# A change to a kernel

A Trainium2 kernel in raw Bass. Each change is traced through the code before it is run; then its result is given, and at the end why.

## The inputs

From the reference program:

~~~python
kernel_name = 'mk_sandwich_d2_jaxref_r8_7ec8b8'
~~~

The reference program's inputs, by name, type and shape:

~~~text
L0_attn_x: float32 [16, 256, 128]
L0_attn_in_proj_w: float32 [128, 512]
L0_attn_conv_w: float32 [256, 4]
L0_attn_conv_b: float32 [256]
L0_attn_x_proj_w: float32 [256, 40]
L0_attn_dt_proj_w: float32 [8, 256]
L0_attn_dt_proj_b: float32 [256]
L0_attn_A_log: float32 [256, 16]
L0_attn_D_param: float32 [256]
L0_attn_out_proj_w: float32 [256, 128]
L0_ffn_wq: float32 [128, 128]
L0_ffn_bq: float32 [128]
L0_ffn_wk: float32 [128, 128]
L0_ffn_bk: float32 [128]
L0_ffn_wv: float32 [128, 128]
L0_ffn_bv: float32 [128]
L0_ffn_wo: float32 [128, 128]
L0_ffn_bo: float32 [128]
L0_ffn_ln1_g: float32 [128]
L0_ffn_ln1_b: float32 [128]
L0_ffn_ln2_g: float32 [128]
L0_ffn_ln2_b: float32 [128]
L0_ffn_wr: float32 [128, 8]
L0_ffn_w1: float32 [8, 128, 512]
L0_ffn_b1: float32 [8, 512]
L0_ffn_w2: float32 [8, 512, 128]
L0_ffn_b2: float32 [8, 128]
L1_attn_W_qkv: float32 [128, 384]
L1_attn_b_qkv: float32 [384]
L1_attn_W_out: float32 [128, 128]
L1_attn_b_out: float32 [128]
L1_ffn_wqkv: float32 [2, 128, 1536]
L1_ffn_q_scale: float32 [2, 64]
L1_ffn_k_scale: float32 [2, 64]
L1_ffn_wo: float32 [2, 512, 128]
L1_ffn_ln_g: float32 [2, 128]
L1_ffn_ln_b: float32 [2, 128]
L1_ffn_w1: float32 [2, 128, 682]
L1_ffn_b1: float32 [2, 682]
L1_ffn_w2: float32 [2, 341, 128]
L1_ffn_b2: float32 [2, 128]
~~~

## The kernel

This version passes the check below. Parts that the changes do not touch are left out, as marked.

~~~python
from contextlib import ExitStack
import numpy as np
import concourse.bass as bass
from concourse import mybir
F32 = mybir.dt.float32
BF16 = mybir.dt.bfloat16
I32, U32 = mybir.dt.int32, mybir.dt.uint32
ALU = mybir.AluOpType
ACT = mybir.ActivationFunctionType
AX = mybir.AxisListType
P = 128
NB, T, C = 16, 256, 128
NTOK = NB * T
EPS = 1e-5
ROW, NOWHERE = C + 1, 1.0e6
NE, CAP, PIVOT = 8, NTOK // 4, NTOK
LIST, NPAIR, FILL = 2 * NTOK, 2 * NTOK, 8
NFILL = 2 * CAP // (P * FILL)
def at_least(eng, sem, value):
    if not isinstance(value, int) or value > 0:
        eng.wait_ge(sem, value)
class Steps:
    def __init__(self, eng, sem, per=0):
        self.eng, self.sem, self.per, self.n, self.base = eng, sem, per, 0, 0
    def turn(self, t):
        assert self.n in (0, self.per), f"{self.n} steps in a turn, {self.per} stated"
        self.base, self.n = t * self.per, 0
    def mark(self, ins):
        self.n += 1
        ins.then_inc(self.sem, 1)
    def settle(self, apart=False):
        self.eng.wait_ge(self.sem, self.base + self.n)
        if apart:
            self.eng.nop(nofuse=True)
# ... lines 35 to 38 left out
    def sb(self, name, shape, dt=F32):
        return self.ctx.enter_context(self.nc.sbuf_tensor(f"{self.tag}_{name}", shape, dt))
    def ps(self, name, shape=(P, 512), dt=F32):
        return self.ctx.enter_context(self.nc.psum_tensor(f"{self.tag}_ps_{name}", list(shape), dt))
    def sem(self, name):
        self.sems.append(self.signals.enter_context(self.nc.semaphore(f"{self.tag}_{name}")))
        return self.sems[-1]
# ... lines 46 to 52 left out
    for sem in sems:
# ... lines 54 to 60 left out
    bc = xp[:, :, 8:40]
# ... lines 62 to 128 left out
    scale = np.concatenate([base[None, :] ** power[:, None]] * 2, axis=1)
# ... lines 130 to 143 left out
        qs, ks = a["L1_ffn_q_scale"][n], a["L1_ffn_k_scale"][n]
# ... lines 145 to 163 left out
def phase_mamba(nc, w, after, signals, x_dram, x1_dram, slot_dram, y_dram, rows_dram):
# ... lines 165 to 170 stand in the diff
        m = Arena(nc, ctx, "m", signals)
        ident = m.sb("ident", [P, P])
# ... lines 173 to 175 left out
        conv_b = m.sb("conv_b", [P, H])
        xp_w = m.sb("xp_w", [P, H, 104])
        dt_w = m.sb("dt_w", [P, 256])
        dt_b = m.sb("dt_b", [P, H])
        a_neg = m.sb("a_neg", [P, H, NS])
        d_col = m.sb("d_col", [P, H])
# ... lines 182 to 195 stand in the diff
        gz = [m.sb(f"gz{i}", [P, H, GT]) for i in range(2)]
        dt = [m.sb(f"dt{i}", [P, H, SQ, T]) for i in range(2)]
        dtu = [m.sb(f"dtu{i}", [P, H, GT]) for i in range(2)]
        raw = m.sb("raw", [P, GT])
        bc = [m.sb(f"bc{i}", [96, GT], BF16) for i in range(2)]
        rest = m.sb("rest", [96, GT])
        mid = m.sb("mid", [96, GT], BF16)
        rest2 = m.sb("rest2", [96, GT])
        e_abs = m.sb("e_abs", [P, H, GT])
        above = m.sb("above", [P, H, GT])
# ... lines 206 to 212 stand in the diff
        ostat = m.sb("ostat", [P, NCH, 6])
        omv = m.sb("omv", [P, NCH, 2])
        ove = m.sb("ove", [P, NCH])
        orstd = m.sb("orstd", [P, NCH])
        onmean, shift_out = m.sb("onmean", [P, NCH]), m.sb("shift_out", [P, NCH])
# ... lines 218 to 229 stand in the diff
        var_ready, rstd_ready, xn_ready = m.sem("var_ready"), m.sem("rstd_ready"), m.sem("xn_ready")
        xT_ps, xT_sb, u_mm, u_sb, z_mm, z_sb = (m.sem(n) for n in ("xT_ps", "xT_sb", "u_mm", "u_sb", "z_mm", "z_sb"))
        bc_mm, raw_rd, rows_out = m.sem("bc_mm"), m.sem("raw_rd"), m.sem("rows_out")
        bc_hi, rest_rd, mid_rd, rest2_rd, bc_rd = (m.sem(n) for n in ("bc_hi", "rest_rd", "mid_rd", "rest2_rd", "bc_rd"))
        dt_mm, pos_rd, ln_sb, dt_rd, dtu_rd = (m.sem(n) for n in ("dt_mm", "pos_rd", "ln_sb", "dt_rd", "dtu_rd"))
        cc_mm, da_rd, bu_rd, scanned, prod_rd, y_acc = (m.sem(n) for n in ("cc_mm", "da_rd", "bu_rd", "scanned", "prod_rd", "y_acc"))
        skip_mm, yg_rd, out_mm, o_sb = m.sem("skip_mm"), m.sem("yg_rd"), m.sem("out_mm"), m.sem("o_sb")
        ovar_ready, orstd_ready, on_act, on_rd = (m.sem(n) for n in ("ovar_ready", "orstd_ready", "on_act", "on_rd"))
        void_rd, filled = m.sem("void_rd"), m.sem("filled")
        in_rstd, out_rstd = m.sem("in_rstd"), m.sem("out_rstd")
        NW = 8
        with nc.Block() as block:
            @block.sync
            def _(sp):
# ... lines 244 to 254 left out
                        sp.dma_start(yv[i - NE * NFILL], void[:, :, 0:C]).then_inc(filled, 16)
# ... lines 256 to 262 stand in the diff
                        sp.wait_ge(rows_out, 16 * (g + 1))
# ... lines 264 to 269 stand in the diff
                sp.dma_start(xt[:, 0, :, :], xv[0]).then_inc(x_in[0], 16)
                sp.dma_start(ident[:, :], w["ident"]).then_inc(id_in, 16)
# ... lines 272 to 282 left out
                for g in range(NG):
# ... lines 284 to 289 stand in the diff
                        after.load(sp)
# ... lines 291 to 293 left out
                    store(g)
# ... lines 295 to 310 stand in the diff
                    n = g * NS + s
                    i = NP * g + s // 2
                    if s == 0:
                        pool.wait_ge(dtu_rd, g + 1)
                    if s % 2 == 0:
                        pool.wait_ge(brow_in[i % RING], 16 * (i // RING + 1))
# ... lines 317 to 334 stand in the diff
            @block.tensor
            def _(pe):
                def transposes(g):
                    pe.wait_ge(xn_ready, g + 1)
                    at_least(pe, o_sb, g - 2)
                    at_least(pe, z_sb, 2 * g)
                    for c in range(NCH):
# ... lines 342 to 348 stand in the diff
                            pe.wait_ge(u_sb, 2 * g + 1)
                    for k in taps:
                        last = pe.matmul(bank2, conv_w[:, k, j * P:(j + 1) * P], xnT[:, :, k:k + T],
                                         start=(k == 0), stop=(k == KC - 1))
# ... lines 353 to 359 stand in the diff
                        pe.wait_ge(z_sb, 2 * g + 1)
                    pe.matmul(bank2, in_w[:, (j + 2) * P:(j + 3) * P], xnT[:, :, KC - 1:KC - 1 + T],
                              start=True, stop=True).then_inc(z_mm, 1)
                def project(g, p):
                    pe.wait_ge(u_sb, 2 * g + 2)
                    for h in range(H):
                        last = pe.matmul(pr[0:104, :], xp_w[:, h, :], u[p][:, h, :], start=(h == 0), stop=(h == 1))
                    last.then_inc(bc_mm, 1)
                def step_size(g, h, bank):
                    if h == 0:
# ... lines 370 to 394 stand in the diff
                        pe.wait_ge(z_sb, 2 * g + 6)
                    at_least(pe, o_sb, g)
                    for c in range(NCH):
                        for h in range(H):
                            last = pe.matmul(pr[:, c * P:(c + 1) * P], yg[:, h, c * P:(c + 1) * P], out_w[:, h, :],
# ... lines 400 to 450 stand in the diff
            @block.scalar
            def _(act):
                own = Steps(act, act_step, per=3)
# ... lines 454 to 464 stand in the diff
                    at_least(act, z_mm, 2 * g)
                    nc.scalar.copy(xnT[:, :, KC - 1:], pr[:, :].rearrange("p (q t) -> p q t", q=SQ)).then_inc(xT_sb, 1)
                def silu(g, p, j, bank):
# ... lines 468 to 479 stand in the diff
                    at_least(act, rest_rd, g)
                    at_least(act, rows_out, 16 * g)
# ... lines 482 to 492 stand in the diff
                    nc.scalar.copy(bc[p][64:96, :], rest2[64:96, :]).then_inc(bc_rd, 1)
                def softplus_linear(g, h, bank):
# ... lines 495 to 504 stand in the diff
                    own.settle()
                    nc.scalar.activation(lnp[:, :, :], e_abs[:, :, :], ACT.Ln, bias=1.0).then_inc(ln_sb, 1)
                def decay(g, p, s):
                    n = g * NS + s
                    if s == 0:
                        act.wait_ge(dt_rd, 2 * g + 2)
# ... lines 511 to 515 left out
                def copy_out(g):
                    act.wait_ge(out_mm, g + 1)
                    at_least(act, on_act, g)
                    nc.scalar.copy(osb[:, :, :].rearrange("p c n -> p (c n)"), pr[:, :]).then_inc(o_sb, 1)
# ... lines 520 to 526 left out
                def body(g, p):
                    q = 1 - p
                    kept = osb[:, :, :].rearrange("p c n -> p (c n)")
                    for s in range(NS):
                        if s + AHEAD < NS:
                            decay(g, p, s + AHEAD)
                        elif g + 1 < NG:
                            decay(g + 1, q, s + AHEAD - NS)
# ... lines 535 to 572 stand in the diff
                            if s == 9:
                                post_norm(g - 1, kept)
                pre_norm(0)
# ... lines 576 to 604 stand in the diff
                for i in range(2):
                    dve.memset(da[i][:, :, :, 0:1], 0.0)
                def weights():
                    dve.wait_ge(conv_in, 32)
                    for k in range(KC):
                        ins = dve.tensor_tensor(conv_w[:, k, :], in_w[:, 0:256], convb[:, :, k], ALU.mult)
# ... lines 611 to 616 left out
                    dve.tensor_scalar(a_neg[:, :, :], a_neg[:, :, :], -1.0, None, ALU.mult).then_inc(w_ready, 1)
# ... lines 618 to 671 stand in the diff
                    for c in range(NCH):
                        post_own.mark(dve.bn_stats(ostat[:, c, :], src[:, c * P:(c + 1) * P]))
                    post_own.settle(apart=True)
                    for c in range(NCH):
                        post_own.mark(dve.bn_aggr(omv[:, c, :], ostat[:, c, :]))
                    post_own.settle()
                    at_least(dve, orstd_ready, g)
                    dve.tensor_scalar(onmean[:, :], omv[:, :, 0], -1.0, None, ALU.mult)
                    dve.tensor_scalar(ove[:, :], omv[:, :, 1], EPS, None, ALU.add).then_inc(ovar_ready, 1)
                def post_add(g):
                    dve.wait_ge(on_act, g + 1)
                    dve.tensor_tensor(xo[g], on[:, :, :], xt[:, g, :, :], ALU.add).then_inc(on_rd, 1)
                def body(g, p):
                    kept = osb[:, :, :].rearrange("p c n -> p (c n)")
                    for s in range(NS):
# ... lines 687 to 722 stand in the diff
                post_stats(NG - 1, pr)
# ... lines 724 to 744 left out
        self.ident = tile("ident", [P, P], "ident")
# ... lines 746 to 758 left out
        self.xt = flat[:, 1024:1024 + (NB + 2) * C].rearrange("p (k c) -> p k c", c=C)
# ... lines 760 to 781 left out
def phase_attention(nc, t, experts, old, signals, w, xa_dram, qk_dram, slot_dram):
    NH, HD, G, J, HP = 16, 8, 4, 4, 32
    NCH = T // P
# ... lines 785 to 788 left out
        ident, wq, wk, bq, bk, wv, wo, bv, bo, wr = t.ident, t.wq, t.wk, t.bq, t.bk, t.wv, t.wo, t.bv, t.bo, t.wr
        g1, b1, g2, b2 = t.g1, t.b1, t.g2, t.b2
        upto, ones, token_id, expert_id, pivot = t.upto, t.ones, t.token_id, t.expert_id, t.pivot
        mhalf = m.sb("mhalf", [P, NCH])
        xn, best, which, row, begin, begin_i = t.xn, t.best, t.which, t.row, t.begin, t.begin_i
        x1_out, xa_out, placed = t.x1_out, t.xa_out, t.placed
        stat, mv = m.sb("stat", [P, NCH, 6]), m.sb("mv", [P, NCH, 2])
        ve, rstd = m.sb("ve", [P, NCH]), m.sb("rstd", [P, NCH])
# ... lines 797 to 818 left out
        mask, before, place = (m.sb(n, [P, NCH, 2, NE]) for n in ("mask", "before", "place"))
# ... lines 820 to 1000 left out
                def project(b):
                    pe.wait_ge(o2_sb, b + 1)
                    for c in range(NCH):
                        last = pe.matmul(flat[1][:, c * P:(c + 1) * P], oT2[:, c * P:(c + 1) * P], wo[:, :],
                                         start=True, stop=True)
                    last.then_inc(wo_mm, 1)
# ... lines 1007 to 1403 left out
    NG, GT, NCH = 8, 512, 4
# ... lines 1405 to 1415 left out
        ident, expert_id, pivot, ln_g, ln_b = t.ident, t.expert_id, t.pivot, t.g2, t.b2
        best, which, row, begin, begin_i = t.best, t.which, t.row, t.begin, t.begin_i
        mhalf = m.sb("mhalf", [P, NCH])
# ... lines 1419 to 1431 left out
        stat = m.sb("stat", [P, NCH, 6])
        mv = [m.sb(f"mv{i}", [P, NCH, 2]) for i in range(2)]
        ve, rstd, shift = ([m.sb(f"{n}{i}", [P, NCH]) for i in range(2)] for n in ("ve", "rstd", "shift"))
        h_ps = [m.ps(f"h{f}") for f in range(NF)]
        y_ps = [m.ps(f"y{i}") for i in range(2)]
        in_ps, back_ps = m.ps("in"), m.ps("back")
        x_in = m.sem("x_in")
# ... lines 1439 to 1666 left out
                def turn(g):
                    dve.wait_ge(rstd_rd, g + 1)
                    at_least(dve, rn_rd, g - 1)
                    dve.scalar_tensor_tensor(shift[g % 2][:, :], mv[g % 2][:, :, 0], -1.0, rstd[g % 2][:, :], ALU.mult,
                                             ALU.mult).then_inc(shift_rd, 1)
# ... lines 1672 to 1689 left out
    NG, SQ, NCH = NB // 2, 2, 4
# ... lines 1691 to 1693 left out
        ident, off, wqkv, bqk, bv = resident.ident, resident.off, resident.wqkv, resident.bqk, resident.win_bv
        bo = resident.win_bo
        wx, wx_in = m.sb("wx", [P, 4, 512]), m.sem("wx_in")
        mhalf = m.sb("mhalf", [P, 6])
        xt, x_in = resident.xt, resident.win_in
        stat, mv = m.sb("stat", [P, 6, 6]), m.sb("mv", [P, 6, 2])
        ve, rstd, sh = (m.sb(n, [P, 6]) for n in ("ve", "rstd", "sh"))
# ... lines 1701 to 1707 left out
        sc, at, aT = (m.sb(n, [P, 4 * SQ * 2, WIN]) for n in ("sc", "at", "aT"))
        on, oT = m.sb("on", [P, SQ * NWIN, WIN]), [m.sb(f"oT{i}", [P, 4, SQ * NWIN, HD]) for i in range(2)]
# ... lines 1710 to 1714 left out
        xo = [m.sb(f"xo{i}", [P, NCH, C]) for i in range(2)]
# ... lines 1716 to 1719 left out
        o_ps, y_ps = m.ps("o"), m.ps("y")
# ... lines 1721 to 1727 left out
        ri_rd, on_rd, oT_rd, y_mm, y_rd = (m.sem(n) for n in ("ri_rd", "on_rd", "oT_rd", "y_mm", "y_rd"))
# ... lines 1729 to 1831 left out
                def project(g):
                    pe.wait_ge(oT_rd, g + 1)
                    at_least(pe, y_rd, g)
                    if g == 0:
                        pe.wait_ge(wx_in, 16)
                    for h in range(4):
                        last = pe.matmul(y_ps[:, :], oT[g % 2][:, h, :, :].rearrange("p k d -> p (k d)"), wx[:, h, :], start=(h == 0), stop=(h == 3))
                    last.then_inc(y_mm, 1)
# ... lines 1840 to 1950 left out
                def turn(g):
                    dve.wait_ge(ex_rd, g + 1)
                    at_least(dve, pv_mm, g)
                    dve.transpose(aT[:, :, :], at[:, :, :]).then_inc(aT_rd, 1)
                    at_least(dve, on_rd, g)
                    dve.tensor_reduce(rs[:, :], at[:, :, :], AX.X, ALU.add).then_inc(rs_rd, 1)
                    dve.wait_ge(rs_rd, g + 1)
                    dve.reciprocal(ri[:, :, :, :], rs[:, :].rearrange("p (i s l) -> p s i l", i=4, s=SQ)).then_inc(ri_rd, 1)
# ... lines 1959 to 2029 left out
        self.ident, self.identb = m.sb("ident", [P, P]), m.sb("identb", [P, P], BF16)
# ... lines 2031 to 2052 left out
        for sem, dst, src in ((self.r_in[g % 2], self.r, r_dram), (self.x3_in, self.x3, x3_dram)):
            rows_ = src[4 * g * P:4 * (g + 1) * P, :].rearrange("(b c p) n -> p b c n", c=2, p=P)
            sp.dma_start(dst[:, 2 * g:2 * g + 2, :, :], rows_).then_inc(sem, 16)
def phase_local(nc, t, old, r_dram, x3_dram, out_dram):
    NH, HD, NP, NCH = 8, 64, 4, 2
    INNER = NH * HD
    U, Q, K = NCH * NP, 0, 1
    NG, FC, GT, NF, HC = 8, 4, 512, 3, C // 2
    ov = out_dram.rearrange("(g c p) n -> g p c n", c=FC, p=P)
    ident, identb, mask, R = t.ident, t.identb, t.mask, t.r
    def group(x, g):
        return x[:, 2 * g:2 * g + 2, :, :].rearrange("p b c n -> p (b c) n")
    with ExitStack() as ctx:
        m = Arena(nc, ctx, "l")
        mhalf = m.sb("mhalf", [P, NH])
# ... lines 2068 to 2073 left out
        c1, c2 = ([m.sb(f"{n}{i}", [P, NH, HD]) for i in range(2)] for n in ("c1", "c2"))
# ... lines 2075 to 2084 left out
        stat, mv = m.sb("stat", [P, FC, 6]), m.sb("mv", [P, FC, 2])
        ve, rstd = m.sb("ve", [P, FC]), m.sb("rstd", [P, FC])
# ... lines 2087 to 2093 left out
        on = m.sb("on", [P, FC, C])
# ... lines 2095 to 2102 left out
        at = [AttentionSignals(m, n) for n in range(2)]
# ... lines 2104 to 2113 left out
        with nc.Block() as block:
# ... lines 2115 to 2203 left out
                def project(n, b, c, x):
                    l, i = at[n], NCH * b + c
                    if c == 0 and x == (K if b == 0 else Q):
                        pe.wait_ge(l.hT_sb, 2 * (b + 1))
                    at_least(pe, l.xT_sb[x], (x + 1) * i)
                    pe.matmul(qk_ps[:, x, :], hT[:, c * P:(c + 1) * P], t.wqkv[n][:, x * INNER:(x + 1) * INNER],
                              start=True, stop=True).then_inc(l.x_mm[x], 1)
# ... lines 2211 to 2538 left out
            def _(dve):
                dve.memset(mhalf[:, :], -0.5)
                def scale_tables(n):
                    for c in range(NCH):
                        ins = dve.tensor_tensor(t.tab[n][:, c, :, :, :], t.tab[n][:, c, :, :, :], t.scale_row[n][:, :, :, :], ALU.mult)
# ... lines 2544 to 2729 left out
def build_program(nc, w, out):
    def scratch(name, shape, dt=F32):
        return nc.dram_tensor(name, shape, dt, kind="Internal").ap()
# ... lines 2733 to 2739 stand in the diff
        old = phase_mamba(nc, w, resident, stages[0], w["L0_attn_x"].rearrange("b t c -> (b t) c"), x1, slots, ys,
# ... lines 2741 to 2770 left out
~~~

## The check

Each version is built for the chip and then run in the instruction-level simulator with its race detector on. The run must end, and the outputs must be finite and agree with the reference within bounds. A version can fail by a data race, a semaphore race, a deadlock, NaN or inf, wrong values, a read of memory that it has not written, or a refusal by the build. The simulator fills memory that was never written with NaN and refuses most reads of bytes that still belong to an earlier tile.

## Change 1, to the kernel above

~~~diff
--- before.py
+++ after.py
@@ -165,6 +165,9 @@
     NG, GT, NCH, SQ = 8, 512, 4, 2
     NS, H, KC = 16, 2, 4
     AHEAD, NP, RING = 2, NS // 2, 4
+    BY_POOL = (2, 6, 9)
+    BY_DVE = tuple(s for s in range(NS) if s not in BY_POOL)
+    ND, NK = len(BY_DVE), len(BY_POOL)
     xv = x_dram.rearrange("(g c p) n -> g p c n", c=NCH, p=P)
     ov = x1_dram.rearrange("(g c p) n -> g p c n", c=NCH, p=P)
     with ExitStack() as ctx:
@@ -182,14 +185,12 @@
         d_diag = m.sb("d_diag", [P, H, P])
         out_w = m.sb("out_w", [P, H, C])
         sel = m.sb("sel", [96, 32, P], BF16)
-        mhalf = m.sb("mhalf", [P, NCH])
+        mhalf = m.sb("mhalf", [P, NG * NCH])
         xt = m.sb("xt", [P, NG, NCH, C])
         void = m.sb("void", [P, FILL, ROW])
-        stat = m.sb("stat", [P, NCH, 6])
-        mv = m.sb("mv", [P, NCH, 2])
-        ve = m.sb("ve", [P, NCH])
-        rstd = m.sb("rstd", [P, NCH])
-        nmean, shift_in = m.sb("nmean", [P, NCH]), m.sb("shift_in", [P, NCH])
+        stat = m.sb("stat", [P, NG * NCH, 6])
+        mv = m.sb("mv", [P, NG * NCH, 2])
+        ve, rstd, nmean, shift_in = (m.sb(n, [P, NG * NCH]) for n in ("ve", "rstd", "nmean", "shift_in"))
         xn = m.sb("xn", [P, NCH, C])
         xnT = m.sb("xnT", [P, SQ, T + KC - 1])
         u = [m.sb(f"u{i}", [P, H, GT]) for i in range(2)]
@@ -206,7 +207,9 @@
         lnp = m.sb("lnp", [P, H, GT])
         brow = [m.sb(f"brow{i}", [P, 2, GT]) for i in range(RING)]
         bu = [m.sb(f"bu{i}", [P, H, GT]) for i in range(4)]
-        hs = [m.sb(f"hs{i}", [P, H, GT]) for i in range(2)]
+        hs = [m.sb(f"hs{i}", [P, H, GT]) for i in range(4)]
+        crow = [m.sb(f"crow{i}", [P, GT]) for i in range(2)]
+        prodk = m.sb("prodk", [P, H, GT])
         prod = [m.sb(f"prod{i}", [P, H, GT]) for i in range(2)]
         yg = m.sb("yg", [P, H, GT])
         osb = m.sb("osb", [P, NCH, C])
@@ -218,12 +221,14 @@
         on = m.sb("on", [P, NCH, C])
         xo = [after.xn[:, NCH * g:NCH * (g + 1), :] for g in range(NG)]
         da = [m.ps(f"da{i}", (P, H, SQ, T)) for i in range(2)]
-        y_ps = [m.ps(f"y_ps{h}") for h in range(H)]
+        y_ps = m.ps("y_ps", (P, H, GT))
         c_ps, pr = m.ps("c_ps"), m.ps("pr")
         w_in, id_in, conv_in = m.sem("w_in"), m.sem("id_in"), m.sem("conv_in")
         conv_rd, mhalf_rd = m.sem("conv_rd"), m.sem("mhalf_rd")
         x_in = [m.sem(f"x_in{i}") for i in range(2)]
         brow_in = [m.sem(f"brow_in{i}") for i in range(RING)]
+        crow_in = [m.sem(f"crow_in{i}") for i in range(2)]
+        prodk_rd, yk_acc = m.sem("prodk_rd"), m.sem("yk_acc")
         x1_out = after.x1_out
         pre_step, post_step, act_step = m.sem("pre_step"), m.sem("post_step"), m.sem("act_step")
         w_ready, a_exp = m.sem("w_ready"), m.sem("a_exp")
@@ -256,7 +261,8 @@
                 def keep_rows(g):
                     sp.wait_ge(raw_rd, g + 1)
                     at_least(sp, bu_rd, NS * (g - 1))
-                    sp.dma_start(rows_dram[g % 2], raw[0:NS, :]).then_inc(rows_out, 16)
+                    at_least(sp, prodk_rd, NK * (g - 1))
+                    sp.dma_start(rows_dram[g % 2], raw[0:2 * NS, :]).then_inc(rows_out, 16)
                 def spread_rows(g, k):
                     i = NP * g + k
                     if k == 0:
@@ -264,6 +270,11 @@
                     at_least(sp, bu_rd, 2 * (i - RING + 1))
                     sp.dma_start(brow[i % RING][:, :, :],
                                  rows_dram[g % 2][2 * k:2 * k + 2, :].partition_broadcast(P)).then_inc(brow_in[i % RING], 16)
+                def spread_c(g, s):
+                    j = NK * g + BY_POOL.index(s)
+                    at_least(sp, prodk_rd, j - 1)
+                    sp.dma_start(crow[j % 2][:, :],
+                                 rows_dram[g % 2][NS + s:NS + s + 1, :].partition_broadcast(P)).then_inc(crow_in[j % 2], 16)
                 def store(g):
                     sp.wait_ge(on_rd, g + 1)
                     sp.dma_start(ov[g], xo[g]).then_inc(x1_out[g % 2], 16)
@@ -284,6 +295,9 @@
                     keep_rows(g)
                     for k in range(NP):
                         spread_rows(g, k)
+                        for s in (2 * k, 2 * k + 1):
+                            if s in BY_POOL:
+                                spread_c(g, s)
                         if g > 0 and k % 2 == 1:
                             fill(4 * (g - 1) + k // 2) if 4 * (g - 1) + k // 2 < NE * NFILL + NPAIR // (P * FILL) else None
                     if g == 0:
@@ -295,16 +309,16 @@
                 sp.wait_ge(filled, 16 * (NE * NFILL + NPAIR // (P * FILL)))
             @block.gpsimd
             def _(pool):
-                def pre_rstd(g):
-                    pool.wait_ge(var_ready, g + 1)
-                    at_least(pool, xn_ready, g)
-                    nc.gpsimd.tensor_tensor(rstd[:, :], ve[:, :], mhalf[:, :], ALU.pow).then_inc(in_rstd, 1)
-                    pool.wait_ge(in_rstd, g + 1)
-                    nc.gpsimd.tensor_tensor(shift_in[:, :], nmean[:, :], rstd[:, :], ALU.mult).then_inc(rstd_ready, 1)
+                def pre_rstd(i, a, b):
+                    ks = slice(a * NCH, b * NCH)
+                    pool.wait_ge(var_ready, i + 1)
+                    nc.gpsimd.tensor_tensor(rstd[:, ks], ve[:, ks], mhalf[:, ks], ALU.pow).then_inc(in_rstd, 1)
+                    pool.wait_ge(in_rstd, i + 1)
+                    nc.gpsimd.tensor_tensor(shift_in[:, ks], nmean[:, ks], rstd[:, ks], ALU.mult).then_inc(rstd_ready, 1)
                 def post_rstd(g):
                     pool.wait_ge(ovar_ready, g + 1)
                     at_least(pool, on_act, g)
-                    nc.gpsimd.tensor_tensor(orstd[:, :], ove[:, :], mhalf[:, :], ALU.pow).then_inc(out_rstd, 1)
+                    nc.gpsimd.tensor_tensor(orstd[:, :], ove[:, :], mhalf[:, 0:NCH], ALU.pow).then_inc(out_rstd, 1)
                     pool.wait_ge(out_rstd, g + 1)
                     nc.gpsimd.tensor_tensor(shift_out[:, :], onmean[:, :], orstd[:, :], ALU.mult).then_inc(orstd_ready, 1)
                 def drive(g, p, s):
@@ -317,18 +331,56 @@
                     at_least(pool, scanned, n - 3)
                     b2 = brow[i % RING][:, s % 2, :].unsqueeze(1).to_broadcast([P, H, GT])
                     nc.gpsimd.tensor_tensor(bu[s % 4][:, :, :], dtu[p][:, :, :], b2, ALU.mult).then_inc(bu_rd, 1)
+                def times_c(g, s):
+                    n, j = g * NS + s, NK * g + BY_POOL.index(s)
+                    pool.wait_ge(crow_in[j % 2], 16 * (j // 2 + 1))
+                    pool.wait_ge(scanned, n + 1)
+                    at_least(pool, yk_acc, j)
+                    c2 = crow[j % 2][:, :].unsqueeze(1).to_broadcast([P, H, GT])
+                    nc.gpsimd.tensor_tensor(prodk[:, :, :], hs[s % 4][:, :, :], c2, ALU.mult).then_inc(prodk_rd, 1)
+                def split(g, p):
+                    pool.wait_ge(bc_hi, g + 1)
+                    nc.gpsimd.tensor_tensor(rest[:, :], raw[0:96, :], bc[p][:, :], ALU.subtract).then_inc(rest_rd, 1)
+                def split_low(g):
+                    pool.wait_ge(mid_rd, g + 1)
+                    at_least(pool, bc_rd, g)
+                    nc.gpsimd.tensor_tensor(rest2[:, :], rest[:, :], mid[:, :], ALU.subtract).then_inc(rest2_rd, 1)
+                def step_input(g, p):
+                    pool.wait_ge(dt_rd, 2 * g + 2)
+                    pool.wait_ge(u_sb, 2 * g + 2)
+                    nc.gpsimd.tensor_tensor(dtu[p][:, :, :], dt[p][:, :, :, :].rearrange("p h q t -> p h (q t)"),
+                                            u[p][:, :, :], ALU.mult).then_inc(dtu_rd, 1)
+                def post_add(g):
+                    pool.wait_ge(on_act, g + 1)
+                    nc.gpsimd.tensor_tensor(xo[g], on[:, :, :], xt[:, g, :, :], ALU.add).then_inc(on_rd, 1)
                 def body(g, p):
+                    q, last = 1 - p, g + 1 == NG
                     for s in range(NS):
                         drive(g, p, s)
+                        if s >= 4 and s - 4 in BY_POOL:
+                            times_c(g, s - 4)
                         if g > 1 and s == 4:
                             post_rstd(g - 2)
-                        if g == NG - 1 and s == 10:
-                            post_rstd(g - 1)
-                        if g + 2 < NG and s == 14:
-                            pre_rstd(g + 2)
+                        if g > 1 and s == 8:
+                            post_add(g - 2)
+                        if not last:
+                            if s == 12:
+                                split(g + 1, q)
+                            if s == 14:
+                                split_low(g + 1)
+                            if s == 15:
+                                step_input(g + 1, q)
+                        else:
+                            if s == 10:
+                                post_rstd(g - 1)
+                            if s == 15:
+                                post_add(g - 1)
                 pool.wait_ge(mhalf_rd, 1)
-                pre_rstd(0)
-                pre_rstd(1)
+                pre_rstd(0, 0, 1)
+                pre_rstd(1, 1, 2)
+                pre_rstd(2, 2, NG)
+                split(0, 0)
+                split_low(0)
                 for g in range(NG):
                     body(g, g % 2)
                 post_rstd(NG - 1)
@@ -342,7 +394,7 @@
                         last = pe.transpose(pr[:, c * P:(c + 1) * P], xn[:, c, :], ident[:, :])
                     last.then_inc(xT_ps, 1)
                 def conv(g, j, taps, bank):
-                    bank2 = bank[:, :].rearrange("p (q t) -> p q t", q=SQ)
+                    bank2 = bank.rearrange("p (q t) -> p q t", q=SQ)
                     if 0 in taps:
                         pe.wait_ge(xT_sb, g + 1)
                         if j == 1 and g > 0:
@@ -353,7 +405,7 @@
                     if KC - 1 in taps:
                         last.then_inc(u_mm, 1)
                 def gate_in(g, j, bank):
-                    bank2 = bank[:, :].rearrange("p (q t) -> p q t", q=SQ)
+                    bank2 = bank.rearrange("p (q t) -> p q t", q=SQ)
                     if j == 0:
                         pe.wait_ge(pos_rd, 2 * g + 2)
                     elif g > 0:
@@ -370,25 +422,31 @@
                         pe.wait_ge(raw_rd, g + 1)
                     elif g > 0:
                         pe.wait_ge(pos_rd, 2 * g + 1)
-                    pe.matmul(bank[:, :], dt_w[96:104, h * P:(h + 1) * P], raw[96:104, :],
+                    pe.matmul(bank, dt_w[96:104, h * P:(h + 1) * P], raw[96:104, :],
                               start=True, stop=True).then_inc(dt_mm, 1)
                 def c_row(g, p, s):
-                    n = g * NS + s
-                    if s == 0:
+                    d = ND * g + BY_DVE.index(s)
+                    if s == BY_DVE[0]:
                         pe.wait_ge(bc_rd, g + 1)
-                    at_least(pe, prod_rd, n)
+                    at_least(pe, prod_rd, d)
                     pe.matmul(c_ps[:, :], sel[:, NS + s, :], bc[p][:, :], start=True, stop=True).then_inc(cc_mm, 1)
                 def add_skip(g, p):
+                    pe.wait_ge(z_sb, 2)
                     at_least(pe, yg_rd, g)
                     for h in range(H):
-                        last = pe.matmul(y_ps[h][:, :], d_diag[:, h, :], u[p][:, h, :], start=True, stop=False)
+                        last = pe.matmul(y_ps[:, h, :], d_diag[:, h, :], u[p][:, h, :], start=True, stop=False)
                     last.then_inc(skip_mm, 1)
                 def add_state(g, s):
-                    n = g * NS + s
-                    pe.wait_ge(prod_rd, n + 1)
+                    d = ND * g + BY_DVE.index(s)
+                    pe.wait_ge(prod_rd, d + 1)
                     for h in range(H):
-                        last = pe.matmul(y_ps[h][:, :], ident[:, :], prod[s % 2][:, h, :], start=False, stop=(s == NS - 1))
+                        last = pe.matmul(y_ps[:, h, :], ident[:, :], prod[d % 2][:, h, :], start=False, stop=(s == NS - 1))
                     last.then_inc(y_acc, 1)
+                def add_pool_state(g, s):
+                    pe.wait_ge(prodk_rd, NK * g + BY_POOL.index(s) + 1)
+                    for h in range(H):
+                        last = pe.matmul(y_ps[:, h, :], ident[:, :], prodk[:, h, :], start=False, stop=False)
+                    last.then_inc(yk_acc, 1)
                 def out_proj(g):
                     pe.wait_ge(yg_rd, g + 1)
                     if g < NG - 2:
@@ -400,51 +458,53 @@
                                              start=(h == 0), stop=(h == 1))
                     last.then_inc(out_mm, 1)
                 def body(g, p):
+                    q = 1 - p
                     add_skip(g, p)
-                    for s in range(NS):
-                        if s + 1 < NS:
-                            c_row(g, p, s + 1)
+                    for i, s in enumerate(BY_DVE):
+                        pe.wait_ge(prod_rd, ND * g + i + 1)
+                        if i + 1 < ND:
+                            c_row(g, p, BY_DVE[i + 1])
                         elif g + 1 < NG:
-                            c_row(g + 1, 1 - p, 0)
-                        add_state(g, s)
+                            c_row(g + 1, q, BY_DVE[0])
                         if g + 1 < NG:
                             if s == 0:
                                 transposes(g + 1)
                             if s == 1:
-                                conv(g + 1, 0, (0, 1), pr)
-                            if s == 2:
-                                conv(g + 1, 0, (2, 3), pr)
+                                conv(g + 1, 0, range(KC), pr[:, :])
                             if s == 3:
-                                conv(g + 1, 1, (0, 1), pr)
+                                conv(g + 1, 1, (0, 1), pr[:, :])
                             if s == 4:
-                                conv(g + 1, 1, (2, 3), pr)
+                                conv(g + 1, 1, (2, 3), pr[:, :])
                             if s == 5:
-                                project(g + 1, 1 - p)
-                            if s == 6:
-                                step_size(g + 1, 0, pr)
+                                project(g + 1, q)
                             if s == 7:
-                                step_size(g + 1, 1, pr)
+                                step_size(g + 1, 0, pr[:, :])
                             if s == 8:
-                                gate_in(g + 1, 0, pr)
+                                step_size(g + 1, 1, pr[:, :])
                             if s == 10:
-                                gate_in(g + 1, 1, pr)
-                            if s == 12 and g > 0:
+                                gate_in(g + 1, 0, pr[:, :])
+                            if s == 12:
+                                gate_in(g + 1, 1, pr[:, :])
+                            if s == 14 and g > 0:
                                 out_proj(g - 1)
                         elif s == 1:
                             out_proj(g - 1)
+                        add_state(g, s)
+                        for k in BY_POOL:
+                            if s == min(d for d in BY_DVE if d > k + 1):
+                                add_pool_state(g, k)
                 pe.wait_ge(id_in, 16)
                 transposes(0)
                 pe.wait_ge(conv_rd, 1)
-                conv(0, 0, range(KC), y_ps[0])
-                conv(0, 1, range(KC), y_ps[1])
+                conv(0, 0, range(KC), y_ps[:, 0, :])
+                conv(0, 1, range(KC), y_ps[:, 1, :])
                 pe.wait_ge(w_ready, 1)
                 project(0, 0)
-                step_size(0, 0, y_ps[0])
-                step_size(0, 1, y_ps[1])
-                gate_in(0, 0, pr)
-                gate_in(0, 1, c_ps)
-                pe.wait_ge(z_sb, 2)
-                c_row(0, 0, 0)
+                step_size(0, 0, y_ps[:, 0, :])
+                step_size(0, 1, y_ps[:, 1, :])
+                c_row(0, 0, BY_DVE[0])
+                gate_in(0, 0, y_ps[:, 0, :])
+                gate_in(0, 1, y_ps[:, 1, :])
                 for g in range(NG):
                     body(g, g % 2)
                 out_proj(NG - 1)
@@ -454,11 +514,12 @@
                 def exp_and_log():
                     nc.scalar.preload_act_table_set("natural_log_exp_and_others")
                 def pre_norm(g):
-                    act.wait_ge(rstd_ready, g + 1)
+                    act.wait_ge(rstd_ready, min(g, 2) + 1)
                     at_least(act, xT_ps, g)
                     for c in range(NCH):
+                        k = NCH * g + c
                         last = nc.scalar.activation(xn[:, c, :], xt[:, g, c, :], ACT.Identity,
-                                                    bias=shift_in[:, c:c + 1], scale=rstd[:, c:c + 1])
+                                                    bias=shift_in[:, k:k + 1], scale=rstd[:, k:k + 1])
                     last.then_inc(xn_ready, 1)
                 def copy_xT(g):
                     act.wait_ge(xT_ps, g + 1)
@@ -468,12 +529,12 @@
                     act.wait_ge(u_mm, 2 * g + j + 1)
                     if j == 0:
                         at_least(act, skip_mm, g - 1)
-                    nc.scalar.activation(u[p][:, j, :], bank[:, :], ACT.Silu, bias=conv_b[:, j:j + 1]).then_inc(u_sb, 1)
+                    nc.scalar.activation(u[p][:, j, :], bank, ACT.Silu, bias=conv_b[:, j:j + 1]).then_inc(u_sb, 1)
                 def silu_gate(g, p, j, bank):
                     act.wait_ge(z_mm, 2 * g + j + 1)
                     if j == 0:
                         at_least(act, yg_rd, g - 1)
-                    nc.scalar.activation(gz[p][:, j, :], bank[:, :], ACT.Silu).then_inc(z_sb, 1)
+                    nc.scalar.activation(gz[p][:, j, :], bank, ACT.Silu).then_inc(z_sb, 1)
                 def keep_raw(g, p):
                     act.wait_ge(bc_mm, g + 1)
                     at_least(act, dt_mm, 2 * g)
@@ -482,11 +543,11 @@
                     nc.scalar.copy(raw[0:104, :], pr[0:104, :]).then_inc(raw_rd, 1)
                 def bc_high(g, p):
                     act.wait_ge(raw_rd, g + 1)
-                    at_least(act, cc_mm, NS * (g - 1))
+                    at_least(act, cc_mm, ND * (g - 1))
                     nc.scalar.copy(bc[p][:, :], raw[0:96, :]).then_inc(bc_hi, 1)
                 def bc_mid(g, p):
                     act.wait_ge(rest_rd, g + 1)
-                    nc.scalar.copy(mid[64:96, :], rest[64:96, :]).then_inc(mid_rd, 1)
+                    nc.scalar.copy(mid[:, :], rest[:, :]).then_inc(mid_rd, 1)
                     nc.scalar.copy(bc[p][32:64, :], rest[32:64, :])
                 def bc_low(g, p):
                     act.wait_ge(rest2_rd, g + 1)
@@ -495,10 +556,10 @@
                     if h == 0:
                         own.turn(g)
                     act.wait_ge(dt_mm, 2 * g + h + 1)
-                    own.mark(nc.scalar.activation(e_abs[:, h, :], bank[:, :], ACT.Abs, bias=dt_b[:, h:h + 1]))
+                    own.mark(nc.scalar.activation(e_abs[:, h, :], bank, ACT.Abs, bias=dt_b[:, h:h + 1]))
                     if h == 0:
                         at_least(act, dt_rd, 2 * g)
-                    nc.scalar.activation(above[:, h, :], bank[:, :], ACT.Relu, bias=dt_b[:, h:h + 1]).then_inc(pos_rd, 1)
+                    nc.scalar.activation(above[:, h, :], bank, ACT.Relu, bias=dt_b[:, h:h + 1]).then_inc(pos_rd, 1)
                 def softplus_log(g):
                     own.settle()
                     own.mark(nc.scalar.activation(e_abs[:, :, :], e_abs[:, :, :], ACT.Exp, scale=-1.0))
@@ -535,38 +596,41 @@
                         if s == 3 and g > 1:
                             post_norm(g - 2, kept)
                         if g + 1 < NG:
-                            if s == 2:
+                            if s == 0 and g == 0:
+                                silu_gate(0, 0, 0, y_ps[:, 0, :])
+                                silu_gate(0, 0, 1, y_ps[:, 1, :])
+                                exp_and_log()
+                            if s == 1:
                                 copy_xT(g + 1)
                             if s == 4:
-                                silu(g + 1, q, 0, pr)
+                                silu(g + 1, q, 0, pr[:, :])
+                                exp_and_log()
+                            if s == 5:
+                                silu(g + 1, q, 1, pr[:, :])
                                 exp_and_log()
                             if s == 6:
-                                silu(g + 1, q, 1, pr)
-                                exp_and_log()
+                                keep_raw(g + 1, q)
                             if s == 7:
-                                keep_raw(g + 1, q)
                                 bc_high(g + 1, q)
                             if s == 8:
-                                softplus_linear(g + 1, 0, pr)
+                                softplus_linear(g + 1, 0, pr[:, :])
                             if s == 9:
-                                softplus_linear(g + 1, 1, pr)
+                                bc_mid(g + 1, q)
+                                softplus_linear(g + 1, 1, pr[:, :])
                             if s == 10:
                                 softplus_log(g + 1)
                             if s == 11:
-                                silu_gate(g + 1, q, 0, pr)
+                                silu_gate(g + 1, q, 0, pr[:, :])
                                 exp_and_log()
                             if s == 12:
-                                bc_mid(g + 1, q)
+                                bc_low(g + 1, q)
                             if s == 13:
-                                silu_gate(g + 1, q, 1, pr)
+                                silu_gate(g + 1, q, 1, pr[:, :])
                                 exp_and_log()
-                            if s == 14:
-                                bc_low(g + 1, q)
-                            if s == 15:
-                                if g > 0:
-                                    copy_out(g - 1)
-                                if g + 2 < NG:
-                                    pre_norm(g + 2)
+                            if s == 14 and g + 2 < NG:
+                                pre_norm(g + 2)
+                            if s == 15 and g > 0:
+                                copy_out(g - 1)
                         else:
                             if s == 3:
                                 copy_out(g - 1)
@@ -576,29 +640,26 @@
                 copy_xT(0)
                 act.wait_ge(w_in, 16 * NW)
                 nc.scalar.activation(a_neg[:, :, :], a_neg[:, :, :], ACT.Exp).then_inc(a_exp, 1)
-                silu(0, 0, 0, y_ps[0])
-                silu(0, 0, 1, y_ps[1])
+                silu(0, 0, 0, y_ps[:, 0, :])
+                pre_norm(1)
+                silu(0, 0, 1, y_ps[:, 1, :])
                 exp_and_log()
                 keep_raw(0, 0)
+                bc_high(0, 0)
                 for h in range(H):
-                    softplus_linear(0, h, y_ps[h])
+                    softplus_linear(0, h, y_ps[:, h, :])
                 softplus_log(0)
-                bc_high(0, 0)
                 bc_mid(0, 0)
                 act.wait_ge(w_ready, 1)
                 decay(0, 0, 0)
                 bc_low(0, 0)
                 decay(0, 0, 1)
-                silu_gate(0, 0, 0, pr)
-                silu_gate(0, 0, 1, c_ps)
-                exp_and_log()
-                pre_norm(1)
                 for g in range(NG):
                     body(g, g % 2)
                 post_norm(NG - 1, pr)
             @block.vector
             def _(dve):
-                pre_own = Steps(dve, pre_step, per=2 * NCH)
+                pre_own = Steps(dve, pre_step)
                 post_own = Steps(dve, post_step, per=2 * NCH)
                 dve.memset(mhalf[:, :], -0.5).then_inc(mhalf_rd, 1)
                 dve.memset(xnT[:, :, 0:KC - 1], 0.0)
@@ -618,54 +679,51 @@
                     dve.wait_ge(w_ready, 1)
                     dve.memset(void[:, :, 0:C], 0.0)
                     dve.memset(void[:, :, C:ROW], NOWHERE).then_inc(void_rd, 1)
-                def pre_stats(g, p, n):
-                    pre_own.turn(g)
-                    dve.wait_ge(x_in[p], n)
-                    for c in range(NCH):
-                        pre_own.mark(dve.bn_stats(stat[:, c, :], xt[:, g, c, :]))
+                def pre_stats(a, b):
+                    ks = slice(a * NCH, b * NCH)
+                    for g in range(a, b):
+                        dve.wait_ge(x_in[g % 2], 16 * (g // 2 + 1))
+                        for c in range(NCH):
+                            pre_own.mark(dve.bn_stats(stat[:, NCH * g + c, :], xt[:, g, c, :]))
                     pre_own.settle(apart=True)
-                    for c in range(NCH):
-                        pre_own.mark(dve.bn_aggr(mv[:, c, :], stat[:, c, :]))
+                    for k in range(a * NCH, b * NCH):
+                        pre_own.mark(dve.bn_aggr(mv[:, k, :], stat[:, k, :]))
                     pre_own.settle()
-                    at_least(dve, rstd_ready, g)
-                    dve.tensor_scalar(nmean[:, :], mv[:, :, 0], -1.0, None, ALU.mult)
-                    dve.tensor_scalar(ve[:, :], mv[:, :, 1], EPS, None, ALU.add).then_inc(var_ready, 1)
-                def split(g, p):
-                    dve.wait_ge(bc_hi, g + 1)
-                    dve.tensor_tensor(rest[:, :], raw[0:96, :], bc[p][:, :], ALU.subtract).then_inc(rest_rd, 1)
-                def split_low(g):
-                    dve.wait_ge(mid_rd, g + 1)
-                    at_least(dve, bc_rd, g)
-                    dve.tensor_tensor(rest2[64:96, :], rest[64:96, :], mid[64:96, :], ALU.subtract).then_inc(rest2_rd, 1)
+                    dve.tensor_scalar(nmean[:, ks], mv[:, ks, 0], -1.0, None, ALU.mult)
+                    dve.tensor_scalar(ve[:, ks], mv[:, ks, 1], EPS, None, ALU.add).then_inc(var_ready, 1)
                 def step_size(g, p):
                     dve.wait_ge(ln_sb, g + 1)
                     at_least(dve, da_rd, NS * (g - 1))
+                    at_least(dve, dtu_rd, g - 1)
                     dve.tensor_tensor(dt[p][:, :, :, :].rearrange("p h q t -> p h (q t)"), above[:, :, :], lnp[:, :, :],
                                       ALU.add).then_inc(dt_rd, 2)
+                def step_input(g, p):
                     dve.wait_ge(dt_rd, 2 * g + 2)
-                    at_least(dve, bu_rd, NS * (g - 1))
                     dve.tensor_tensor(dtu[p][:, :, :], dt[p][:, :, :, :].rearrange("p h q t -> p h (q t)"),
                                       u[p][:, :, :], ALU.mult).then_inc(dtu_rd, 1)
                 def scan(g, p, s):
                     n = g * NS + s
                     dve.wait_ge(da_rd, n + 1)
                     dve.wait_ge(bu_rd, n + 1)
-                    at_least(dve, prod_rd, n - 1)
-                    dve.tensor_tensor_scan(hs[s % 2][:, :, :].rearrange("p h t -> p (h t)"),
+                    if n >= 4 and (n - 4) % NS in BY_POOL:
+                        dve.wait_ge(prodk_rd, NK * ((n - 4) // NS) + BY_POOL.index((n - 4) % NS) + 1)
+                    elif n >= 4:
+                        dve.wait_ge(prod_rd, ND * ((n - 4) // NS) + BY_DVE.index((n - 4) % NS) + 1)
+                    dve.tensor_tensor_scan(hs[s % 4][:, :, :].rearrange("p h t -> p (h t)"),
                                            da[s % 2][:, :, :, :].rearrange("p h q t -> p (h q t)"),
                                            bu[s % 4][:, :, :].rearrange("p h t -> p (h t)"), 0.0, ALU.mult, ALU.add).then_inc(scanned, 1)
                 def times_c(g, s):
-                    n = g * NS + s
-                    dve.wait_ge(cc_mm, n + 1)
+                    n, d = g * NS + s, ND * g + BY_DVE.index(s)
+                    dve.wait_ge(cc_mm, d + 1)
                     dve.wait_ge(scanned, n + 1)
-                    at_least(dve, y_acc, n - 1)
+                    at_least(dve, y_acc, d - 1)
                     c2 = c_ps[:, :].unsqueeze(1).to_broadcast([P, H, GT])
-                    dve.tensor_tensor(prod[s % 2][:, :, :], hs[s % 2][:, :, :], c2, ALU.mult).then_inc(prod_rd, 1)
+                    dve.tensor_tensor(prod[d % 2][:, :, :], hs[s % 4][:, :, :], c2, ALU.mult).then_inc(prod_rd, 1)
                 def gate(g, p):
-                    dve.wait_ge(y_acc, NS * (g + 1))
+                    dve.wait_ge(y_acc, ND * (g + 1))
+                    dve.wait_ge(yk_acc, NK * (g + 1))
                     at_least(dve, out_mm, g)
-                    dve.tensor_tensor(yg[:, 0, :], y_ps[0][:, :], gz[p][:, 0, :], ALU.mult)
-                    dve.tensor_tensor(yg[:, 1, :], y_ps[1][:, :], gz[p][:, 1, :], ALU.mult).then_inc(yg_rd, 1)
+                    dve.tensor_tensor(yg[:, :, :], y_ps[:, :, :], gz[p][:, :, :], ALU.mult).then_inc(yg_rd, 1)
                 def post_stats(g, src):
                     post_own.turn(g)
                     dve.wait_ge(o_sb if g < NG - 1 else out_mm, g + 1)
@@ -687,36 +745,25 @@
                         scan(g, p, s)
                         if s == 1 and g > 0:
                             gate(g - 1, 1 - p)
-                        if s > 0:
+                        if s > 0 and s - 1 in BY_DVE:
                             times_c(g, s - 1)
-                        elif g > 0:
+                        elif s == 0 and g > 0:
                             times_c(g - 1, NS - 1)
-                        if s == 0 and g > 1:
+                        if s == 1 and g > 1:
                             post_stats(g - 2, kept)
-                        if s == 5 and g > 1:
-                            post_add(g - 2)
                         if g + 1 < NG:
-                            if s == 8:
-                                split(g + 1, 1 - p)
-                            if s == 9 and g + 2 < NG:
-                                pre_stats(g + 2, p, 8 * (g + 2 - p) + 16)
-                            if s == 11:
+                            if s == 12:
                                 step_size(g + 1, 1 - p)
-                            if s == 13:
-                                split_low(g + 1)
-                        else:
-                            if s == 5:
-                                post_stats(g - 1, kept)
-                            if s == 11:
-                                post_add(g - 1)
+                        elif s == 5:
+                            post_stats(g - 1, kept)
                     if g == NG - 1:
                         times_c(g, NS - 1)
-                pre_stats(0, 0, 16)
+                pre_stats(0, 1)
                 weights()
-                pre_stats(1, 1, 16)
+                pre_stats(1, 2)
+                pre_stats(2, NG)
                 step_size(0, 0)
-                split(0, 0)
-                split_low(0)
+                step_input(0, 0)
                 for g in range(NG):
                     body(g, g % 2)
                 gate(NG - 1, 1)
@@ -2733,7 +2780,7 @@
     x1, xa, x2, x3, r0 = (scratch(n, (NTOK, C)) for n in ("x1", "xa", "x2", "x3", "r0"))
     slots, ys = scratch("slots", (NE * LIST, ROW)), scratch("ys", (NPAIR, C))
     qk = [scratch(f"qk{i}", (P, 2 * T)) for i in range(2)]
-    state_rows = [scratch(f"state_rows{i}", (16, 512)) for i in range(2)]
+    state_rows = [scratch(f"state_rows{i}", (32, 512)) for i in range(2)]
     kept, *stages = (ExitStack() for _ in range(5))
     with ExitStack() as ctx:
         resident = Resident(nc, ctx, kept, stages[3], w)
~~~

### Trace

1. The hunks in order.
- Constants: `BY_POOL = (2, 6, 9)`, ND = 13, NK = 3.
- `mhalf`, `stat`, `mv`, `ve`, `rstd`, `nmean`, `shift_in` grow to 32 columns.
- `hs` ring 2 → 4; new `crow[2]`, `prodk`.
- `y_ps` becomes one two-bank tensor; new `crow_in`, `prodk_rd`, `yk_acc`.
- SP: `keep_rows` stores 32 rows; new `spread_c`.
- Pool: batched `pre_rstd`; gains `times_c`, `split`, `split_low`, `step_input`, `post_add`.
- PE: counts in ND; new `add_pool_state`; group 0 gates go into `y_ps`; `add_skip` waits on `z_sb`.
- ACT: steps reslotted; `mid` written whole; group 0 `silu_gate` moved into `body`.
- DVE: batched `pre_stats`; `step_input` split off; new `scan` waits.
- `state_rows` becomes (32, 512).

2. Space and operands. SBUF grows by 8 KiB (`hs`) + 4 (`crow`) + 4 (`prodk`) + about 1.4 KiB per partition. The total cannot be formed, since `Resident` is left out. PSUM holds 4 + 2 + 1 + 1 = 8 banks. The Trainium skill, PSUM — Partial Sum Buffer, bars GpSimd from PSUM; every new Pool operand (`hs`, `crow`, `raw`, `bc`, `mid`, `dt`, `u`, `on`, `xt` among them) is in SBUF. `gate` has one PSUM input.

3. Batched statistics. `pre_own` has base 0 and n keeps rising (4, 8, 12, 16, 40, 64), matching the marks. `x_in[1]` is waited at 16, 32, 48, 64 for g = 1, 3, 5, 7, the same values as the old `8 * (g + 2 - p) + 16`. The loads behind these counts are left out. `pre_norm(2)` waits `rstd_ready >= 3`, which is the third `pre_rstd`, covering columns 8 to 31. The slices are disjoint.

4. Group 0 gates into `y_ps`. Can `gate_in(0, 1, y_ps[:, 1, :])` overwrite the bank while ACT reads it? `gate_in(0, 0)` waits `pos_rd >= 2`, raised by the Relu of h = 1, the last read of both banks. `add_skip(0)` then waits `z_sb >= 2`, raised by the two `silu_gate(0, ...)` at ACT s = 0. Those follow `decay(0, 0, 2)`, which should need scan 0; scan 0 needs `da_rd >= 1` and `bu_rd >= 1`, both obtainable without PE's `body`. No cycle.

5. Bank `pr` at g = 0. `transposes(1)` waits `z_sb >= 2`, which comes after `keep_raw(0)` has read `pr`. `conv(1, 0)` waits `xT_sb >= 2`, `conv(1, 1)` waits `u_sb >= 3`, `project` `u_sb >= 4`, `step_size` `raw_rd`, then `pos_rd`. `gate_in(1, 0)` waits `pos_rd >= 4`, `gate_in(1, 1)` `z_sb >= 3`. At g = 1, `out_proj(0)` waits `z_sb >= 6`, raised at ACT s = 13. `transposes(3)` waits `o_sb >= 1`, from `copy_out(0)` at ACT body 1, s = 15. The last reader is named each time.

6. `crow` and `prodk`. j = 0, 1, 2 for g = 0. `spread_c` with j = 2 waits `prodk_rd >= 1`, which frees slot 0. `crow_in[0]` is waited at 16, then 32, with one DMA in flight. `times_c` j waits `yk_acc >= j`. `keep_rows(2)` waits `prodk_rd >= 3`, so the reads of `rows_dram[0]` have landed. `raw[16:32]` is written by `keep_raw`'s copy of 104 rows.

7. Deadlock around the Pool product. Pool runs `times_c(g, k)` after `drive(k + 4)`, which needs `scanned >= k + 2`. `scan(k + 4)` waits for that product. `add_pool_state` sits after `add_state` at s = 4, 8, 11.
- k = 2: PE blocks after `add_state(4)`. DVE's `times_c(4)` follows `scan(5)`, with `c_row(4)` issued at PE s = 3. Pool's `drive(6)` needs only `scanned >= 4`, and the product follows. `c_row(5)` precedes `add_state(4)`.
- k = 9: Pool needs `split(g + 1)` at s = 12, which needs `bc_hi` from ACT s = 7 and `project` at PE s = 5, both earlier. `drive(13)` needs scan 10. PE waits after s = 11, and ACT s = 11 needs `gate_in(.., 0)` from PE s = 10, already issued.
- SP: `spread_c(g, 9)` waits for the product of state 6, at Pool s = 10, which needs `brow` pair 5, issued after pair 4. State 9 belongs to k = 4, and `spread_c(g, 9)` with j = 2 waits `prodk_rd >= 1`, the product of state 2 at Pool s = 6, not state 6. That needs pair 3 only, so the suspicion closes. `spread_c(g, 6)` at k = 3 waits for the previous group's state 9.

8. Ring `hs` and `prod`. `scan(6)` waits `prodk_rd >= 1`; `scan(7)` waits `prod_rd >= 3` (state 3, index 2), issued after `scan(4)`. `scan(16)` waits for state 12, index 9, count 10. `prod[d % 2]` is reused under `y_acc >= d - 1`. `gate` waits for both accumulation counts, and `times_c(g, 0)` follows `gate(g - 1)` in DVE order.

9. Group boundary. Pool s = 15 runs `step_input(g + 1)` after `dt_rd`, from DVE s = 12, which needs `ln_sb` from ACT s = 10. ACT s = 9 runs `bc_mid`, which waits `rest_rd >= g + 2`, raised by `split` at Pool s = 12. Can Pool reach s = 12 while ACT stands at s = 9? `drive(12)` waits `scanned >= n - 3`, a count of 9, so scans 0 to 8. ACT at s = 9 has issued `decay` up to 11, so scan 8 can run. Pool's `times_c(6)` needs `yk_acc >= 1`, from PE s = 4. DVE before `scan(8)` runs `times_c(5)` after `scan(6)` and nothing of state 6. All of it is reachable. PE s = 10 waits `pos_rd`, raised right after `bc_mid`, and `decay(12)` follows. ACT s = 12 `bc_low` needs `split_low` at Pool s = 14. That needs `drive(14)`, so scans to 10, and `times_c(9)` with `yk_acc >= 2` from PE s = 8. DVE's `times_c(8)` needs `c_row(8)`, issued at PE s = 7. This resolves as well.

10. Removed and moved waits. `at_least(dve, bu_rd, ...)` guarded `dtu[p]`. Pool's own drives of group g − 2 read it, and later drives waited `scanned`, which waited `bu_rd`, so the order holds transitively. `dt[p]` gains `dtu_rd >= g - 1`. `u[p]` is overwritten at ACT s = 4 after decays that waited on scans, which followed `dtu_rd`. `mid` is rewritten by `bc_mid(g + 1)`; earlier, `bc_low(g)` waited `rest2_rd`. `rest` is rewritten by `split(g + 1)` after `bc_hi`, which follows `keep_raw` and `bc_low(g)` on ACT. The copy into `bc[32:64]` carries no increment and is covered by `bc_rd` of the later ACT copy. `split_low` reads `rest` through `rest_rd` then `mid_rd`.

11. `bc[q]` against `c_row`. `cc_mm >= ND * (g - 1)` keeps the earlier form; for group 2 it is 13, all rows of group 0. `c_ps` is reused under `prod_rd >= d`.

12. Output path. `post_stats(g - 2)` at DVE s = 1 needs `o_sb` from the previous body. ACT s = 3 `post_norm` needs `post_rstd` at Pool s = 4, which needs scan 0 only. `copy_out` waits `on_act`, which follows those statistics. `post_norm`'s wait on `on_rd` is left out; `post_add` at Pool s = 8 precedes the next `post_norm`. In the last body `post_norm(6)` at ACT s = 9 needs Pool s = 10, so scans to 6, and `post_stats(6)` at DVE s = 5 needs `copy_out(6)` at ACT s = 3, from `out_proj` at PE s = 1. Reachable.

13. Weighing. No certain fault was found. The riskiest new accesses are the `y_ps` reuse at group 0, closed by `pe.wait_ge(z_sb, 2)`, and `prodk`, closed by `yk_acc >= j`. The open risk is SBUF space after about 17 KiB of growth. A pass is forecast.

Verdict before the run: it passes the check (chance of passing: 62 in 100).

### Result

The version passed the check.

## Why change 1 passed

A near version failed with a data race:

~~~text
RaceCondition: Serialization hazard (Pool instruction with Q7 core 0 reading SBUF partitions 64-79 then Pool instruction with Q7 core 4 reading SBUF partitions 64-79): the earlier instruction is Pool instruction #13 and engine Pool is only synchronized with Pool instructions through #12 when the current instruction issues; two Q7 cores both reading, or both writing, the same 16 SBUF partitions at the same time can corrupt data and hang the Pool engine (seen on trn2 hardware). Make the Pool engine wait for the earlier instruction's completion before it issues the current one.
Earlier instruction:
[cut]
~~~

From that version to this one:

~~~diff
--- before.py
+++ after.py
@@ -345,5 +345,5 @@
                     pool.wait_ge(mid_rd, g + 1)
                     at_least(pool, bc_rd, g)
-                    nc.gpsimd.tensor_tensor(rest2[64:96, :], rest[64:96, :], mid[64:96, :], ALU.subtract).then_inc(rest2_rd, 1)
+                    nc.gpsimd.tensor_tensor(rest2[:, :], rest[:, :], mid[:, :], ALU.subtract).then_inc(rest2_rd, 1)
                 def step_input(g, p):
                     pool.wait_ge(dt_rd, 2 * g + 2)
@@ -548,5 +548,5 @@
                 def bc_mid(g, p):
                     act.wait_ge(rest_rd, g + 1)
-                    nc.scalar.copy(mid[64:96, :], rest[64:96, :]).then_inc(mid_rd, 1)
+                    nc.scalar.copy(mid[:, :], rest[:, :]).then_inc(mid_rd, 1)
                     nc.scalar.copy(bc[p][32:64, :], rest[32:64, :])
                 def bc_low(g, p):
~~~

The riskiest place is `split_low`, which moved from DVE to Pool. The message states the deciding rule: two Q7 cores both reading, or both writing, the same 16 SBUF partitions at once can corrupt data and hang Pool on trn2. Cores are counted from the operand's start partition.

The near version kept `rest2[64:96, :], rest[64:96, :], mid[64:96, :]`, so core 0 read partitions 64-79. The next Pool instruction read them through core 4, as a start-0 operand does. The message text shown does not name the pair, but `split_low` is the only printed Pool instruction there with operands that start at partition 64. The prologue fits: `split_low(0)` directly follows `split(0, 0)`, whose completion Pool has seen through `rest_rd` and `mid_rd`, and `drive(0, 0, 0)` comes next. This matches synchronization through #12 with #13 still open. The printed lines make `split_low(0)` the eighth Pool compute instruction, so the number 13 itself cannot be recounted from them. Drives wait only on `dtu_rd`, `brow_in` and `scanned`, none raised by `split_low`. In the original kernel the same slices ran on DVE, where no Q7 cores are involved.

The passing version uses `rest2[:, :], rest[:, :], mid[:, :]`, so every printed Pool operand starts at partition 0 and partitions 64-79 always belong to core 4. That wider read needs `mid[0:64]` written, which `nc.scalar.copy(mid[:, :], rest[:, :])` does before raising `mid_rd`. The Trainium skill, GPSIMD Engine Reference, warns that consecutive Pool instructions are no barrier between cores. The chip: not run.

The trace in hindsight. The forecast was right, but for incomplete reasons: step 2 checked Pool operands only against PSUM, and no step examined their start partitions, so the widened `split_low` and `mid` were never tied to the core hazard. Steps 4 to 11 closed the bank, ring and deadlock risks.

Step 7, "`spread_c(g, 9)` waits for the product of state 6", is false and was corrected in place: j = 2 waits `prodk_rd >= 1`, state 2. Step 7 also counts the wait of `drive` one too high three times: `at_least(pool, scanned, n - 3)` gives `scanned >= k + 1` for `drive(k + 4)`, 3 for `drive(6)`, and a count of 10, scans 0 to 9, for `drive(13)`. The true waits are weaker, so the conclusion stands. Step 12, "needs scan 0 only", holds for `drive(4)` alone: `post_rstd` also waits `ovar_ready`, which `post_stats` raises at DVE s = 1, after `scan(1)`.

Steps 3, 4 (`decay` on scans), 10 (same) and 12 (`post_norm` on `on_rd`) rested on left-out lines. The result settles the SBUF space doubt of step 13.

To carry over. When an instruction on a partition slice moves from DVE to Pool, check its start partition against neighbouring Pool instructions: where two operands overlap in partitions and both are read, or both written, different starts put different Q7 cores on the same 16 partitions, which needs a completion wait or an explicit drain between them. If the slice is widened to start at 0, check that every added partition of each input is written first.
